# Two conditioned attention blocks, linear then softmax, over 64 sequences

A Trainium2 kernel in Tile, and a series of changes to it. Each change is traced through the code, then its result is given.

Setup loads the weights, transposes the small vectors and turns the conditioning input into per-layer scale and shift tiles. The 64 sequences go in 16 groups of four: `block0` applies linear attention and `block1` softmax attention, and `zip(*steps)` interleaves `block0` of group `g + 1` with `block1` of group `g`. TensorE multiplies and transposes into one-bank `mm` tiles and two-bank `s` tiles in PSUM, while VectorE, ScalarE and GpSimd normalize, exponentiate and evacuate into rotating SBUF tiles. The results are added into the `x` tiles, which `block1` stores to `out`. Semaphores derived from each tile's accesses order the engines, and a tile's slot is reused once its last accessor is done.

## The inputs

The reference program's inputs, by name, type and shape:

~~~text
x: float32 [64, 128, 512]
cond_2048: float32 [64, 1024]
mask_BxSx1_fk1: float32 [64, 128, 1]
mask_BxS_ff1: float32 [64, 128]
L0_cond_ln_w: float32 [512]
L0_cond_ln_b: float32 [512]
L0_cond_Wq: float32 [512, 512]
L0_cond_bq: float32 [512]
L0_cond_Wk: float32 [512, 512]
L0_cond_bk: float32 [512]
L0_cond_Wv: float32 [512, 512]
L0_cond_bv: float32 [512]
L0_cond_W_emb: float32 [1024, 1024]
L0_cond_b_emb: float32 [1024]
L0_cond_ln2_w: float32 [512]
L0_cond_ln2_b: float32 [512]
L0_cond_W_out: float32 [512, 512]
L0_cond_b_out: float32 [512]
L1_cond_norm_w: float32 [512]
L1_cond_norm_b: float32 [512]
L1_cond_q_w: float32 [512, 512]
L1_cond_q_b: float32 [512]
L1_cond_k_w: float32 [512, 512]
L1_cond_k_b: float32 [512]
L1_cond_v_w: float32 [512, 512]
L1_cond_v_b: float32 [512]
L1_cond_emb_w: float32 [1024, 1024]
L1_cond_emb_b: float32 [1024]
L1_cond_sb_norm_w: float32 [512]
L1_cond_sb_norm_b: float32 [512]
L1_cond_out_w: float32 [512, 512]
L1_cond_out_b: float32 [512]
~~~

## The kernel

This version passes the check below.

~~~python
from contextlib import ExitStack
import concourse.bass as bass
import concourse.tile as tile
from concourse import mybir
from concourse.masks import make_identity
from concourse._compat import with_exitstack
FP = mybir.dt.float32
AF = mybir.ActivationFunctionType
ALU = mybir.AluOpType
AX = mybir.AxisListType
PSUM = bass.MemoryType.PSUM
P = 128
G = 4
EPS = 1e-5
NEG = 1.0e6
_COLS = [
    ("L0_cond_ln_w", 4),
    ("L0_cond_ln_b", 4),
    ("L0_cond_bk", 4),
    ("L0_cond_ln2_w", 4),
    ("L0_cond_ln2_b", 4),
    ("L0_cond_b_emb", 8),
    ("L1_cond_norm_w", 4),
    ("L1_cond_norm_b", 4),
    ("L1_cond_q_b", 4),
    ("L1_cond_k_b", 4),
    ("L1_cond_sb_norm_w", 4),
    ("L1_cond_sb_norm_b", 4),
    ("L1_cond_emb_b", 8),
]
_ROWS = ["L0_cond_bq", "L0_cond_bv", "L0_cond_b_out", "L1_cond_v_b", "L1_cond_out_b"]
_MATS = [
    "L0_cond_Wk",
    "L0_cond_Wq",
    "L0_cond_Wv",
    "L0_cond_W_out",
    "L1_cond_q_w",
    "L1_cond_k_w",
    "L1_cond_v_w",
    "L1_cond_out_w",
]
@with_exitstack
def cond_blocks(ctx: ExitStack, tc: tile.TileContext, a: dict, out: bass.AP):
    nc = tc.nc
    x = a["x"]
    B, S, D = x.shape
    NC = D // P
    H0, D0 = 8, 64
    H1, D1 = 16, 32
    TE = a["cond_2048"].shape[1]
    NT = TE // P
    NG = B // G
    T = G * S
    const = ctx.enter_context(tc.tile_pool(name="const", bufs=1))
    wpool = ctx.enter_context(tc.tile_pool(name="weights", bufs=1))
    ps = ctx.enter_context(tc.tile_pool(name="ps", bufs=4, space=PSUM))
    ps2 = ctx.enter_context(tc.tile_pool(name="ps2", bufs=2, space=PSUM))
    xp = ctx.enter_context(tc.tile_pool(name="xp", bufs=8))
    def load_x(g):
        tiles = []
        for b in range(G):
            xt = xp.tile([P, D], FP, tag="x", name=f"x_{g}_{b}")
            nc.sync.dma_start(xt, x[g * G + b])
            tiles.append(xt)
        return tiles
    def mm_tile(name):
        return ps.tile([P, 512], FP, tag="mm", name=name)
    ident = const.tile([P, P], FP, name="ident")
    make_identity(nc, ident)
    mhalf = const.tile([P, 1], FP, name="mhalf")
    nc.gpsimd.memset(mhalf, -0.5)
    cond = {0: [None, None], 1: [None, None]}
    for layer in (0, 1):
        for i in range(2):
            cond[layer][i] = const.tile([P, NC, B], FP, name=f"cond{layer}{i}")
    mask0T = const.tile([P, B], FP, name="mask0T")
    mask1T = const.tile([P, B], FP, name="mask1T")
    ncols = sum(n for _, n in _COLS)
    cols = const.tile([P, ncols], FP, name="cols")
    col_at, at = {}, 0
    for name, n in _COLS:
        col_at[name] = at
        at += n
    def col(name, c):
        return cols[:, col_at[name] + c : col_at[name] + c + 1]
    def cols_of(name):
        return cols[:, col_at[name] : col_at[name] + NC]
    x_of = {0: load_x(0)}
    w = {}
    for name in _MATS:
        w[name] = wpool.tile([P, NC, D], FP, name=name)
    rows = {}
    for name in _ROWS:
        rows[name] = const.tile([P, D], FP, name=f"row_{name}")
    with tc.tile_pool(name="setup", bufs=1) as sp, tc.tile_pool(name="wemb", bufs=4) as wep:
        vrow = sp.tile([ncols, P], FP, name="vrow")
        for name, n in _COLS:
            nc.scalar.dma_start(
                vrow[col_at[name] : col_at[name] + n, :],
                a[name].rearrange("(c p) -> c p", p=P),
            )
        ce = sp.tile([B, TE], FP, name="ce")
        nc.scalar.dma_start(ce, a["cond_2048"])
        m0 = sp.tile([B, S], FP, name="m0")
        nc.scalar.dma_start(m0, a["mask_BxSx1_fk1"].rearrange("b s o -> b (s o)"))
        m1 = sp.tile([B, S], FP, name="m1")
        nc.scalar.dma_start(m1, a["mask_BxS_ff1"])
        for name in _MATS[:3]:
            nc.sync.dma_start(w[name], a[name].rearrange("(c p) f -> p c f", p=P))
        for name in _ROWS[:3]:
            nc.sync.dma_start(rows[name], a[name].partition_broadcast(P))
        wemb = {}
        for layer, name in ((0, "L0_cond_W_emb"), (1, "L1_cond_emb_w")):
            for kc in range(NT):
                wt = wep.tile([P, 2 * D], FP, tag="wemb", name=f"wemb_{layer}_{kc}")
                nc.scalar.dma_start(wt, a[name][kc * P : (kc + 1) * P, :])
                wemb[layer, kc] = wt
            if layer == 0:
                for name in _MATS[3:]:
                    nc.sync.dma_start(w[name], a[name].rearrange("(c p) f -> p c f", p=P))
                for name in _ROWS[3:]:
                    nc.sync.dma_start(rows[name], a[name].partition_broadcast(P))
        pt = mm_tile("ps_cols")
        nc.tensor.transpose(pt[:, :ncols], vrow, ident[:ncols, :ncols])
        nc.vector.tensor_copy(cols, pt[:, :ncols])
        pt = mm_tile("ps_masks")
        nc.tensor.transpose(pt[:, :B], m0, ident[:B, :B])
        nc.tensor.transpose(pt[:, B : 2 * B], m1, ident[:B, :B])
        nc.vector.tensor_copy(mask0T, pt[:, :B])
        nc.vector.tensor_copy(mask1T, pt[:, B : 2 * B])
        th = sp.tile([B, TE], FP, name="th")
        nc.scalar.activation(th, ce, AF.Tanh, scale=0.5)
        nc.gpsimd.tensor_scalar_mul(ce, ce, 0.5)
        nc.vector.scalar_tensor_tensor(th, th, 1.0, ce, ALU.add, ALU.mult)
        seT = sp.tile([P, NT, B], FP, name="seT")
        pt = mm_tile("ps_seT")
        for kc in range(NT):
            nc.tensor.transpose(
                pt[:, kc * B : (kc + 1) * B], th[:, kc * P : (kc + 1) * P], ident[:B, :B]
            )
        nc.vector.tensor_copy(seT.rearrange("p k b -> p (k b)"), pt[:, : NT * B])
        for layer, lw, lb, be in (
            (0, "L0_cond_ln2_w", "L0_cond_ln2_b", "L0_cond_b_emb"),
            (1, "L1_cond_sb_norm_w", "L1_cond_sb_norm_b", "L1_cond_emb_b"),
        ):
            pe = ps2.tile([P, 2, 512], FP, tag="s", name=f"ps_e{layer}")
            for kc in range(NT):
                for h in range(2):
                    nc.tensor.matmul(
                        pe[:B, h, :],
                        lhsT=seT[:, kc, :],
                        rhs=wemb[layer, kc][:, h * D : (h + 1) * D],
                        start=(kc == 0),
                        stop=(kc == NT - 1),
                    )
            eo = sp.tile([B, 2 * D], FP, tag="eo", name=f"eo{layer}")
            nc.scalar.copy(eo, pe[:B].rearrange("p h f -> p (h f)"))
            pt = mm_tile(f"ps_eT{layer}")
            for c in range(2 * NC):
                nc.tensor.transpose(
                    pt[:, c * B : (c + 1) * B], eo[:, c * P : (c + 1) * P], ident[:B, :B]
                )
            ca, cb = cond[layer]
            for c in range(NC):
                s1 = sp.tile([P, B], FP, tag="s1", name=f"s1_{layer}_{c}")
                s2 = sp.tile([P, B], FP, tag="s2", name=f"s2_{layer}_{c}")
                nc.vector.tensor_scalar(
                    s1, pt[:, c * B : (c + 1) * B], col(be, c), 1.0, ALU.add, ALU.add
                )
                nc.vector.tensor_scalar(
                    s2, pt[:, (NC + c) * B : (NC + c + 1) * B], col(be, NC + c), None, ALU.add
                )
                nc.vector.tensor_scalar(ca[:, c, :], s1, col(lw, c), 0.5, ALU.mult, ALU.mult)
                nc.vector.scalar_tensor_tensor(s2, s1, col(lb, c), s2, ALU.mult, ALU.add)
                nc.vector.tensor_scalar_mul(cb[:, c, :], s2, 0.5)
    p1 = ctx.enter_context(tc.tile_pool(name="p1", bufs=1))
    p2 = ctx.enter_context(tc.tile_pool(name="p2", bufs=2))
    sm = ctx.enter_context(tc.tile_pool(name="sm", bufs=4))
    NBD = 2
    abds = []
    for i in range(NBD):
        t = const.tile([P, NC, P], FP, name=f"abd{i}")
        nc.vector.memset(t, 0.0)
        abds.append(t)
    NV1 = 2
    v1s = []
    for i in range(NV1):
        t = const.tile([P, H1, D1 + 1], FP, name=f"v1_{i}")
        nc.vector.memset(t, 1.0)
        v1s.append(t)
    def normalized(dst, src, name):
        st = sm.tile([P, 6], FP, tag="st", name=f"st_{name}")
        nc.vector.bn_stats(st, src)
        mv = sm.tile([P, 2], FP, tag="mv", name=f"mv_{name}")
        nc.vector.bn_aggr(mv, st)
        r = sm.tile([P, 2], FP, tag="r", name=f"r_{name}")
        nc.gpsimd.tensor_scalar(r[:, 0:1], mv[:, 0:1], -1.0, 0.0, ALU.mult, ALU.add)
        nc.gpsimd.tensor_scalar(mv[:, 1:2], mv[:, 1:2], EPS, 1.0, ALU.add, ALU.mult)
        nc.gpsimd.tensor_tensor(r[:, 1:2], mv[:, 1:2], mhalf, ALU.pow)
        nc.gpsimd.tensor_scalar(dst, src, r[:, 0:1], r[:, 1:2], ALU.add, ALU.mult)
        return dst
    def to_features(src, name):
        pt = mm_tile(f"pt_{name}")
        for c in range(NC):
            cs = slice(c * P, (c + 1) * P)
            nc.tensor.transpose(pt[:, cs], src[:, cs], ident)
        return pt.rearrange("p (c t) -> p c t", c=NC)
    def by_chunk(ap):
        return ap.unsqueeze(2).to_broadcast([P, NC, P])
    def project_tokens(xT, wt, b, name):
        po = mm_tile(name)
        for c in range(NC):
            nc.tensor.matmul(
                po,
                lhsT=xT[:, c, b * P : (b + 1) * P],
                rhs=wt[:, c, :],
                start=(c == 0),
                stop=(c == NC - 1),
            )
        return po
    def project_features(xT, wt, m, name):
        po = mm_tile(name)
        for c in range(NC):
            nc.tensor.matmul(
                po,
                lhsT=wt[:, c, m * P : (m + 1) * P],
                rhs=xT[:, c, :],
                start=(c == 0),
                stop=(c == NC - 1),
            )
        return po
    def mask_bias(ap, g, tag):
        mk = (p1 if tag == "mk0" else p2).tile([P, T], FP, tag=tag, name=f"{tag}_{g}")
        nc.sync.dma_start(mk, ap[g * T : (g + 1) * T].partition_broadcast(P))
        nc.gpsimd.tensor_scalar(mk, mk, -1.0, NEG, ALU.add, ALU.mult)
        return mk
    def block_input(xT, x_b, b, name, lw, lb):
        xh = p2.tile([P, D], FP, tag="xh", name=f"xh{name}")
        pt = to_features(normalized(xh, x_b, f"x{name}"), f"x{name}")
        dst = xT[:, :, b * P : (b + 1) * P]
        nc.vector.tensor_tensor(dst, pt, by_chunk(cols_of(lw)), ALU.mult)
        nc.gpsimd.tensor_tensor(dst, dst, by_chunk(cols_of(lb)), ALU.add)
    def block_output(y, x_b, gb, layer, name, wt, brow):
        nc.gpsimd.tensor_tensor(x_b, x_b, rows[brow], ALU.add)
        pt = to_features(normalized(y, y, f"y{name}"), f"y{name}")
        ca, cb = cond[layer]
        gT = p2.tile([P, NC, P], FP, tag="gT", name=f"gT{name}")
        nc.vector.tensor_tensor(gT, pt, by_chunk(ca[:, :, gb]), ALU.mult)
        nc.gpsimd.tensor_tensor(gT, gT, by_chunk(cb[:, :, gb]), ALU.add)
        t = p2.tile([P, NC, P], FP, tag="tanh", name=f"tanh{name}")
        nc.scalar.activation(t, gT, AF.Tanh)
        nc.vector.scalar_tensor_tensor(gT, t, 1.0, gT, ALU.add, ALU.mult)
        po = project_tokens(gT, wt, 0, f"po{name}")
        nc.vector.tensor_tensor(x_b, po, x_b, ALU.add)
    def block0(xs, g):
        mk = mask_bias(a["mask_BxSx1_fk1"].rearrange("b s o -> (b s o)"), g, "mk0")
        xT = p1.tile([P, NC, T], FP, tag="xT0", name=f"xT0_{g}")
        for b in range(G):
            block_input(xT, xs[b], b, f"0_{g}_{b}", "L0_cond_ln_w", "L0_cond_ln_b")
        kT = p1.tile([P, NC, T], FP, tag="kT0", name=f"kT0_{g}")
        ksum = sm.tile([P, NC, G], FP, tag="ksum", name=f"ksum_{g}", bufs=2)
        for m in range(NC):
            pk = project_features(xT, w["L0_cond_Wk"], m, f"pk0_{g}_{m}")
            nc.vector.scalar_tensor_tensor(
                kT[:, m, :], pk, col("L0_cond_bk", m), mk, ALU.add, ALU.add
            )
            k3 = kT[:, m, :].rearrange("p (b t) -> p b t", b=G)
            mx = sm.tile([P, G], FP, tag="kmx", name=f"kmx_{g}_{m}")
            nc.vector.tensor_reduce(mx, k3, AX.X, ALU.max)
            nc.gpsimd.tensor_tensor(
                k3, k3, mx.unsqueeze(2).to_broadcast([P, G, P]), ALU.subtract
            )
            nc.scalar.activation(kT[:, m, :], kT[:, m, :], AF.Exp)
            nc.vector.tensor_reduce(ksum[:, m, :], k3, AX.X, ALU.add)
        nc.vector.reciprocal(ksum, ksum)
        yield
        for b in range(G):
            n = f"{g}_{b}"
            tok = slice(b * P, (b + 1) * P)
            pq = project_tokens(xT, w["L0_cond_Wq"], b, f"pq0_{n}")
            eq = p2.tile([P, D], FP, tag="eq", name=f"eq_{n}")
            nc.vector.tensor_tensor(eq, pq, rows["L0_cond_bq"], ALU.add)
            q3 = eq.rearrange("p (h d) -> p h d", h=H0)
            mx = sm.tile([P, H0], FP, tag="qmx", name=f"qmx_{n}")
            nc.vector.tensor_reduce(mx, q3, AX.X, ALU.max)
            nc.gpsimd.tensor_tensor(
                q3, q3, mx.unsqueeze(2).to_broadcast([P, H0, D0]), ALU.subtract
            )
            nc.scalar.activation(eq, eq, AF.Exp)
            rq = sm.tile([P, H0], FP, tag="rq", name=f"rq_{n}")
            nc.vector.tensor_reduce(rq, q3, AX.X, ALU.add)
            nc.vector.reciprocal(rq, rq)
            pv = project_tokens(xT, w["L0_cond_Wv"], b, f"pv0_{n}")
            v0 = p2.tile([P, D], FP, tag="v0", name=f"v0_{n}")
            nc.vector.tensor_tensor(v0, pv, rows["L0_cond_bv"], ALU.add)
            nc.scalar.activation(
                v0, v0, AF.Copy, scale=mask0T[:, g * G + b : g * G + b + 1]
            )
            ek = p2.tile([P, D], FP, tag="ek", name=f"ek_{n}")
            pt = mm_tile(f"ptk_{n}")
            for c in range(NC):
                nc.tensor.transpose(pt[:, c * P : (c + 1) * P], kT[:, c, tok], ident)
            nc.scalar.copy(ek, pt)
            eqT = p2.tile([P, D], FP, tag="eqT", name=f"eqT_{n}")
            pt = mm_tile(f"ptq_{n}")
            for c in range(NC):
                nc.tensor.transpose(
                    pt[:, c * P : (c + 1) * P], eq[:, c * P : (c + 1) * P], ident
                )
            nc.scalar.copy(eqT, pt)
            pa = mm_tile(f"pa_{n}")
            for c in range(NC):
                cs = slice(c * P, (c + 1) * P)
                nc.tensor.matmul(pa[:, cs], lhsT=ek[:, cs], rhs=v0[:, cs], start=True, stop=True)
            abd = abds[(g * G + b) % NBD]
            pa3 = pa.rearrange("p (c l) -> p c l", c=NC)
            for j in range(2):
                r = slice(j * D0, (j + 1) * D0)
                nc.vector.tensor_tensor(
                    abd[r, :, r],
                    pa3[r, :, r],
                    ksum[r, :, b : b + 1].to_broadcast([D0, NC, D0]),
                    ALU.mult,
                )
            py = mm_tile(f"py0_{n}")
            for c in range(NC):
                cs = slice(c * P, (c + 1) * P)
                nc.tensor.matmul(py[:, cs], lhsT=eqT[:, cs], rhs=abd[:, c, :], start=True, stop=True)
            y = p2.tile([P, D], FP, tag="y", bufs=3, name=f"y0_{n}")
            nc.vector.tensor_tensor(
                y.rearrange("p (h d) -> p h d", h=H0),
                py.rearrange("p (h d) -> p h d", h=H0),
                rq.unsqueeze(2).to_broadcast([P, H0, D0]),
                ALU.mult,
            )
            block_output(y, xs[b], g * G + b, 0, f"0_{n}", w["L0_cond_W_out"], "L0_cond_b_out")
            yield
    def block1(xs, g):
        mk = mask_bias(a["mask_BxS_ff1"].rearrange("b s -> (b s)"), g, "mk1")
        xT = p1.tile([P, NC, T], FP, tag="xT1", name=f"xT1_{g}")
        for b in range(G):
            block_input(xT, xs[b], b, f"1_{g}_{b}", "L1_cond_norm_w", "L1_cond_norm_b")
        qT = p1.tile([P, NC, T], FP, tag="qT1", name=f"qT1_{g}")
        kT = p1.tile([P, NC, T], FP, tag="kT1", name=f"kT1_{g}")
        for m in range(NC):
            for dst, wn, bn in ((qT, "L1_cond_q_w", "L1_cond_q_b"), (kT, "L1_cond_k_w", "L1_cond_k_b")):
                pj = project_features(xT, w[wn], m, f"pj_{wn}_{g}_{m}")
                nc.scalar.activation(dst[:, m, :], pj, AF.Identity, bias=col(bn, m))
        yield
        for b in range(G):
            n = f"{g}_{b}"
            tok = slice(b * P, (b + 1) * P)
            pv = project_tokens(xT, w["L1_cond_v_w"], b, f"pv1_{n}")
            v1 = v1s[(g * G + b) % NV1]
            vv = v1[:, :, 0:D1]
            nc.vector.tensor_tensor(
                vv,
                pv.rearrange("p (h l) -> p h l", h=H1),
                rows["L1_cond_v_b"].rearrange("p (h l) -> p h l", h=H1),
                ALU.add,
            )
            nc.scalar.activation(vv, vv, AF.Copy, scale=mask1T[:, g * G + b : g * G + b + 1])
            y = p2.tile([P, D], FP, tag="y", bufs=3, name=f"y1_{n}")
            y4 = y.rearrange("p (s r l) -> p r s l", r=4, l=D1)
            for j in range(2):
                pS = ps2.tile([P, 2, 512], FP, tag="s", name=f"pS_{n}_{j}")
                for s in range(NC):
                    for i in range(2):
                        r = slice((2 * j + i) * D1, (2 * j + i + 1) * D1)
                        nc.tensor.matmul(
                            pS[:, i, s * P : (s + 1) * P],
                            lhsT=qT[r, s, tok],
                            rhs=kT[r, s, tok],
                            start=True,
                            stop=True,
                        )
                ss = p2.tile([P, 8, P], FP, tag="ss", bufs=3, name=f"ss_{n}_{j}")
                nc.vector.tensor_tensor(
                    ss,
                    pS.rearrange("p i (s m) -> p (i s) m", m=P),
                    mk[:, tok].unsqueeze(1).to_broadcast([P, 8, P]),
                    ALU.add,
                )
                mx = sm.tile([P, 8], FP, tag="smx", name=f"smx_{n}_{j}")
                nc.vector.tensor_reduce(mx, ss, AX.X, ALU.max)
                nc.gpsimd.tensor_tensor(
                    ss, ss, mx.unsqueeze(2).to_broadcast([P, 8, P]), ALU.subtract
                )
                nc.scalar.activation(ss, ss, AF.Exp)
                pT = p2.tile([P, 8, P], FP, tag="pT", name=f"pT_{n}_{j}")
                for i in range(2):
                    pt = mm_tile(f"ptp_{n}_{j}_{i}")
                    for s in range(NC):
                        nc.tensor.transpose(pt[:, s * P : (s + 1) * P], ss[:, 4 * i + s, :], ident)
                    dst = pT[:, 4 * i : 4 * i + 4, :].rearrange("p s m -> p (s m)")
                    if i == 0:
                        nc.scalar.copy(dst, pt)
                    else:
                        nc.vector.tensor_copy(dst, pt)
                py = mm_tile(f"py1_{n}_{j}")
                py3 = py[:, : 8 * (D1 + 1)].rearrange("p (k l) -> p k l", k=8)
                for i in range(2):
                    for s in range(NC):
                        nc.tensor.matmul(
                            py3[:, 4 * i + s, :],
                            lhsT=pT[:, 4 * i + s, :],
                            rhs=v1[:, 4 * s + 2 * j + i, :],
                            start=True,
                            stop=True,
                        )
                rs = sm.tile([P, 8], FP, tag="rs", name=f"rs_{n}_{j}")
                nc.vector.reciprocal(rs, py3[:, :, D1 : D1 + 1].rearrange("p k o -> p (k o)"))
                nc.vector.tensor_tensor(
                    y4[:, 2 * j : 2 * j + 2, :, :],
                    py3[:, :, 0:D1].rearrange("p (i s) l -> p i s l", i=2),
                    rs.rearrange("p (i s) -> p i s", i=2).unsqueeze(3).to_broadcast([P, 2, NC, D1]),
                    ALU.mult,
                )
            block_output(y, xs[b], g * G + b, 1, f"1_{n}", w["L1_cond_out_w"], "L1_cond_out_b")
            nc.sync.dma_start(out[g * G + b], xs[b])
            yield
    for _ in block0(x_of[0], 0):
        pass
    for g in range(NG):
        steps = [block1(x_of.pop(g), g)]
        if g + 1 < NG:
            x_of[g + 1] = load_x(g + 1)
            steps.insert(0, block0(x_of[g + 1], g + 1))
        for _ in zip(*steps):
            pass
_INS = (
    ["x", "cond_2048", "mask_BxSx1_fk1", "mask_BxS_ff1", "L0_cond_W_emb", "L1_cond_emb_w"]
    + _MATS
    + _ROWS
    + [name for name, _ in _COLS]
)
_OUTS = [((64, 128, 512), "float32")]
def kernel(**inputs):
    import numpy as _np
    import concourse.bacc as _bacc
    import concourse.tile as _tile
    from concourse import mybir as _mybir
    from concourse.bass_utils import run_bass_kernel_spmd as _run
    nc = _bacc.Bacc("TRN2", target_bir_lowering=False, num_devices=1)
    arrays, args = {}, {}
    for name in _INS:
        v = _np.ascontiguousarray(inputs[name])
        arrays[f"in_{name}_dram"] = v
        args[name] = nc.dram_tensor(
            f"in_{name}_dram", v.shape, _mybir.dt.from_np(v.dtype), kind="ExternalInput"
        ).ap()
    outs = [
        nc.dram_tensor(f"out_{i}_dram", shape, _mybir.dt.from_np(_np.dtype(dtype)), kind="ExternalOutput").ap()
        for i, (shape, dtype) in enumerate(_OUTS)
    ]
    with _tile.TileContext(nc) as tc:
        cond_blocks(tc, args, *outs)
    r = _run(nc, [arrays], core_ids=[0])
    return r.results[0]["out_0_dram"]
~~~

## The check

Each version is built for the chip and then run in the instruction-level simulator with its race detector on. The run must end, and the outputs must be finite and agree with the reference within bounds. A version can fail by a data race (a PSUM bank conflict among them), a semaphore race, a deadlock, NaN or inf, wrong values, a read of memory that it has not written, or a refusal by the build. The simulator fills memory that was never written with NaN and refuses most reads of bytes that still belong to an earlier tile. Tile gives a tile its slot at its first write; tiles of one tag take their slots in the order in which the code first writes them, while other ready work may be reordered; a deadlock over slots is found when the kernel is built.

## Change 1, to the kernel above

~~~diff
--- before.py
+++ after.py
@@ -273,7 +273,7 @@
             nc.scalar.activation(kT[:, m, :], kT[:, m, :], AF.Exp)
             nc.vector.tensor_reduce(ksum[:, m, :], k3, AX.X, ALU.add)
         nc.vector.reciprocal(ksum, ksum)
-        yield
+        ys = []
         for b in range(G):
             n = f"{g}_{b}"
             tok = slice(b * P, (b + 1) * P)
~~~

The change replaces the first `yield` in `block0`, after the reciprocal of `ksum`, with an unused list `ys`. Two things are to be checked: whether the `xp` and `y` slots are released in an order that lets the first writes proceed as the code now issues them, and whether `zip(*steps)` resumes `block1` often enough that every `out[g * G + b]` is stored.

`load_x(g + 1)` takes four of the eight `xp` slots, and from `g` = 1 on those were last accessed in the steps of group `g - 1`, which the code has already issued. A `y` tile is last read by the four transposes of `to_features` in its own `block_output`, and that call stands before the next `y` is first written. Every release therefore precedes the first write that needs it, and the slots hold.

`block0` now has one `yield`, inside the loop over `b`, so it yields four times. `block1` yields five times: once after the projections and once for each `b`. `steps.insert(0, ...)` puts `block0` first. In round one `block1` issues its projections, and in rounds two to four it handles `b` = 0, 1, 2. In round five `block0` is exhausted, and `zip` ends without resuming `block1`.

The body for `b` = 3, with `nc.sync.dma_start(out[g * G + b], xs[b])`, is never issued for `g` = 0 to 14. Only `g` = 15 runs alone and completes. `out[3]`, `out[7]` and so on to `out[59]` are never written and hold NaN in the simulator.

Verdict: it produces NaN or inf.

Result: the version produced NaN or inf.

~~~text
output 0 (64, 128, 512): relative error nan (under 2e-2 is asked for); farthest at (3, 0, 0): nan for 1.7597293853759766; 983040 of 4194304 elements are not finite
~~~

## Change 2, to the kernel above

~~~diff
--- before.py
+++ after.py
@@ -64,7 +64,7 @@
             tiles.append(xt)
         return tiles
     def mm_tile(name):
-        return ps.tile([P, 512], FP, tag="mm", name=name)
+        return ps.tile([P, 512], FP, tag="m"+("1" if any(t in name for t in ("py1","pj_","pv1","ptp","po1","pt_y1","pt_x1")) else "0"), bufs=2, name=name)
     ident = const.tile([P, P], FP, name="ident")
     make_identity(nc, ident)
     mhalf = const.tile([P, 1], FP, name="mhalf")
@@ -244,10 +244,10 @@
         nc.gpsimd.tensor_tensor(x_b, x_b, rows[brow], ALU.add)
         pt = to_features(normalized(y, y, f"y{name}"), f"y{name}")
         ca, cb = cond[layer]
-        gT = p2.tile([P, NC, P], FP, tag="gT", name=f"gT{name}")
+        gT = p2.tile([P, NC, P], FP, tag="gT"+name[0], bufs=1, name=f"gT{name}")
         nc.vector.tensor_tensor(gT, pt, by_chunk(ca[:, :, gb]), ALU.mult)
         nc.gpsimd.tensor_tensor(gT, gT, by_chunk(cb[:, :, gb]), ALU.add)
-        t = p2.tile([P, NC, P], FP, tag="tanh", name=f"tanh{name}")
+        t = p2.tile([P, NC, P], FP, tag="tanh"+name[0], bufs=1, name=f"tanh{name}")
         nc.scalar.activation(t, gT, AF.Tanh)
         nc.vector.scalar_tensor_tensor(gT, t, 1.0, gT, ALU.add, ALU.mult)
         po = project_tokens(gT, wt, 0, f"po{name}")
@@ -326,7 +326,7 @@
             for c in range(NC):
                 cs = slice(c * P, (c + 1) * P)
                 nc.tensor.matmul(py[:, cs], lhsT=eqT[:, cs], rhs=abd[:, c, :], start=True, stop=True)
-            y = p2.tile([P, D], FP, tag="y", bufs=3, name=f"y0_{n}")
+            y = p2.tile([P, D], FP, tag="y0", bufs=2, name=f"y0_{n}")
             nc.vector.tensor_tensor(
                 y.rearrange("p (h d) -> p h d", h=H0),
                 py.rearrange("p (h d) -> p h d", h=H0),
@@ -360,7 +360,7 @@
                 ALU.add,
             )
             nc.scalar.activation(vv, vv, AF.Copy, scale=mask1T[:, g * G + b : g * G + b + 1])
-            y = p2.tile([P, D], FP, tag="y", bufs=3, name=f"y1_{n}")
+            y = p2.tile([P, D], FP, tag="y1", bufs=2, name=f"y1_{n}")
             y4 = y.rearrange("p (s r l) -> p r s l", r=4, l=D1)
             for j in range(2):
                 pS = ps2.tile([P, 2, 512], FP, tag="s", name=f"pS_{n}_{j}")
~~~

The change splits the `mm` PSUM tag into `m0` and `m1` with two slots each, and gives `gT`, `tanh` and `y` separate tags per layer. Two things are to be checked: whether the name test in `mm_tile` gives each layer's tiles slots that are released before their next first write, and whether the single `gT` and `tanh` slots are free of pending readers when rewritten.

Layer 1 names its `mm_tile` tiles with `pj_`, `pv1`, `ptp`, `py1`, `po1`, `pt_x1` or `pt_y1`. Setup and layer 0 names, such as `pk0_`, `pq0_`, `ptk_` and `pt_y0`, contain none of these strings. The two tags take two one-bank slots each, four banks beside the four of `ps2`. Within a tag each tile's readers are issued before the next tile is written: `ptp` is copied into `pT` before `py1`, and `py1` is read by the reciprocal and the multiply into `y4` before the next `ptp`. Each release precedes the write that waits for it, so no circle closes.

`name[0]` is `0` or `1`. `gT` is last read by the four matmuls of `project_tokens(gT, wt, 0, ...)`, and `t` by the `scalar_tensor_tensor` before them. The next tile of either tag is first written in that layer's next `block_output`, so one slot is enough. A `y0` or `y1` tile is last read by the transposes in its own `block_output`, before the next tile of its tag is written, so two slots hold.

`p2` now needs 60 KiB. With `const` 23.4, `weights` 64, `xp` 16, `p1` 42 and `sm` 1.1, the total is 206.5 KiB, within the 208 KiB usable per the Trainium skill, "SBUF — State Buffer".

Verdict: it passes the check.

Result: the version passed the check.

## Change 3, on top of change 2

~~~diff
--- before.py
+++ after.py
@@ -244,7 +244,7 @@
         nc.gpsimd.tensor_tensor(x_b, x_b, rows[brow], ALU.add)
         pt = to_features(normalized(y, y, f"y{name}"), f"y{name}")
         ca, cb = cond[layer]
-        gT = p2.tile([P, NC, P], FP, tag="gT"+name[0], bufs=1, name=f"gT{name}")
+        gT = p2.tile([P, NC, P], FP, tag="gT"+name[0], bufs=2, name=f"gT{name}")
         nc.vector.tensor_tensor(gT, pt, by_chunk(ca[:, :, gb]), ALU.mult)
         nc.gpsimd.tensor_tensor(gT, gT, by_chunk(cb[:, :, gb]), ALU.add)
         t = p2.tile([P, NC, P], FP, tag="tanh"+name[0], bufs=1, name=f"tanh{name}")
@@ -326,7 +326,7 @@
             for c in range(NC):
                 cs = slice(c * P, (c + 1) * P)
                 nc.tensor.matmul(py[:, cs], lhsT=eqT[:, cs], rhs=abd[:, c, :], start=True, stop=True)
-            y = p2.tile([P, D], FP, tag="y0", bufs=2, name=f"y0_{n}")
+            y = p2.tile([P, D], FP, tag="y", bufs=3, name=f"y0_{n}")
             nc.vector.tensor_tensor(
                 y.rearrange("p (h d) -> p h d", h=H0),
                 py.rearrange("p (h d) -> p h d", h=H0),
@@ -360,7 +360,7 @@
                 ALU.add,
             )
             nc.scalar.activation(vv, vv, AF.Copy, scale=mask1T[:, g * G + b : g * G + b + 1])
-            y = p2.tile([P, D], FP, tag="y1", bufs=2, name=f"y1_{n}")
+            y = p2.tile([P, D], FP, tag="y", bufs=3, name=f"y1_{n}")
             y4 = y.rearrange("p (s r l) -> p r s l", r=4, l=D1)
             for j in range(2):
                 pS = ps2.tile([P, 2, 512], FP, tag="s", name=f"pS_{n}_{j}")
@@ -374,7 +374,7 @@
                             start=True,
                             stop=True,
                         )
-                ss = p2.tile([P, 8, P], FP, tag="ss", bufs=3, name=f"ss_{n}_{j}")
+                ss = p2.tile([P, 8, P], FP, tag="ss", bufs=2, name=f"ss_{n}_{j}")
                 nc.vector.tensor_tensor(
                     ss,
                     pS.rearrange("p i (s m) -> p (i s) m", m=P),
~~~

The change gives each layer's `gT` tag two slots, returns `y` to one shared tag of three slots, and reduces `ss` to two. Two things are to be checked: whether the `y` slots shared by `block0` and `block1` come free for the first writes that need them, and whether each `ss` slot is released by its transposes before the tile two allocations later needs it.

In each round of `zip(*steps)` that has both blocks, the step of `block0` is issued before that of `block1`, so the first writes of `y` alternate `y0`, `y1` for each `b`. After its multiplies, a `y` tile is accessed by `bn_stats`, the in-place `tensor_scalar` and four transposes, all inside the `block_output` call of its own step. That call is issued before the next `y` is first written. With three slots, a first write can wait only for earlier `y` tiles, whose accessors all stand earlier in the code, so a slot comes free for it.

`ss` is written from `pS`, changed in place by the subtraction and `Exp`, and last read by eight transposes, two values of `i` times four of `s`. These precede the next `ss` in the code, so the tile two allocations later finds its slot released by instructions that do not depend on it.

For space, `gT` takes 8 KiB over two tags, `y` 6 and `ss` 8. `tanh` and the remaining tags take 36, so `p2` is 58 KiB and all pools sum to 204.5 of 208 KiB. Apart from that space, the second `gT` slot per layer loosens a wait.

Verdict: it passes the check.

Result: the version passed the check.

## Change 4, to the kernel above

This one passes the check and is taken as given; a later change starts from it.

~~~diff
--- before.py
+++ after.py
@@ -64,7 +64,7 @@
             tiles.append(xt)
         return tiles
     def mm_tile(name):
-        return ps.tile([P, 512], FP, tag="mm", name=name)
+        return ps.tile([P, 512], FP, tag="m"+("1" if any(t in name for t in ("py1","pj_","pv1","ptp","po1","pt_y1","pt_x1")) else "0"), bufs=2, name=name)
     ident = const.tile([P, P], FP, name="ident")
     make_identity(nc, ident)
     mhalf = const.tile([P, 1], FP, name="mhalf")
@@ -374,7 +374,7 @@
                             start=True,
                             stop=True,
                         )
-                ss = p2.tile([P, 8, P], FP, tag="ss", bufs=3, name=f"ss_{n}_{j}")
+                ss = p2.tile([P, 8, P], FP, tag="ss", bufs=2, name=f"ss_{n}_{j}")
                 nc.vector.tensor_tensor(
                     ss,
                     pS.rearrange("p i (s m) -> p (i s) m", m=P),
~~~

## Change 5, to the kernel above

~~~diff
--- before.py
+++ after.py
@@ -360,7 +360,7 @@
                 ALU.add,
             )
             nc.scalar.activation(vv, vv, AF.Copy, scale=mask1T[:, g * G + b : g * G + b + 1])
-            y = p2.tile([P, D], FP, tag="y", bufs=3, name=f"y1_{n}")
+            y = p2.tile([P, D], FP, tag="y1", bufs=2, name=f"y1_{n}")
             y4 = y.rearrange("p (s r l) -> p r s l", r=4, l=D1)
             for j in range(2):
                 pS = ps2.tile([P, 2, 512], FP, tag="s", name=f"pS_{n}_{j}")
~~~

The change moves the `y` tile of `block1` to its own tag `y1` with two slots, leaving three slots under `y` for `block0`. Two things are to be checked: whether each `y1` slot is released by the transposes in `block_output` before its next first write, and whether all the pools, with both tags in `p2`, fit in the SBUF bytes of a partition.

A `y1` tile is written by the two multiplies into `y4`, one per `j`. It is then normalized in place and last read by the four transposes of `to_features` inside `block_output`. That call ends before the next `b` of `block1` writes a new `y1`, so two slots are released in time.

`y` keeps three slots of 2 KiB for `block0`, and `y1` adds two more. `p2` then holds eight tags at 4 KiB (`mk1`, `xh`, `gT`, `tanh`, `eq`, `v0`, `ek`, `eqT`), `y` at 6, `y1` at 4, `ss` at 12 and `pT` at 8, which is 62 KiB. Ahead of it stand `const` with 23.4 KiB, `weights` with 8 × 8 = 64, `xp` with 16 and `p1` with 2 + 5 × 8 = 42. The sum is 207.4 KiB.

The Trainium skill, "SBUF — State Buffer", gives about 208 KiB usable: 224 less 16 of descriptor scratch. `sm` is the last pool, with nine tags of 128 bytes once each slot is padded to a multiple of 32 bytes, 1.125 KiB. Less than 0.6 KiB remains for it, so the build cannot place `sm`.

Verdict: the build refuses it.

Result: the version was refused by the build.

~~~text
ValueError: Not enough space for pool "sm" with 1.125 kb per partition, max_allocated=0 in MemoryType.SB. There was 0.4375 kb per partition left
  Pool allocated at kernel.py:178
  line 457, in kernel: cond_blocks(tc, args, *outs)
~~~

## Change 6, to the kernel above

~~~diff
--- before.py
+++ after.py
@@ -54,7 +54,7 @@
     const = ctx.enter_context(tc.tile_pool(name="const", bufs=1))
     wpool = ctx.enter_context(tc.tile_pool(name="weights", bufs=1))
     ps = ctx.enter_context(tc.tile_pool(name="ps", bufs=4, space=PSUM))
-    ps2 = ctx.enter_context(tc.tile_pool(name="ps2", bufs=2, space=PSUM))
+    ps2 = ctx.enter_context(tc.tile_pool(name="ps2", bufs=1, space=PSUM))
     xp = ctx.enter_context(tc.tile_pool(name="xp", bufs=8))
     def load_x(g):
         tiles = []
~~~

The change reduces the PSUM pool `ps2` from two buffers to one, so the tag `s` has a single slot. Two things are to be checked: whether the copy into `eo` can release the first layer's `pe` before the second layer's first matmul, and whether the add into `ss` can release each `pS` before the next `pS` is written.

`pe` of layer 0 is filled by two accumulation groups, `h` = 0 and 1, each in its own 2 KiB bank. Its only reader is `nc.scalar.copy(eo, ...)`. That copy needs the finished groups and the single `eo` slot, which is empty for layer 0. Nothing it needs comes from the second `pe`, so it runs and frees the slot. The first matmul of layer 1 stands later and waits for it.

After setup, only `block1` uses the tag `s`. Eight matmuls fill a `pS`, each with `start=True` on its own 128 columns. The Trainium skill, "PSUM — Partial Sum Buffer", states that such a start clears written-bits and leaves data, so finished columns survive. The sole reader is the `tensor_tensor` add into `ss`.

That add needs the mask tile and one of three `ss` slots, whose earlier occupant is last read by transposes issued before it. It needs nothing from the next `pS`, whose first matmul waits for the add. The two `j` halves give up their overlap in PSUM, and the order holds. The pools now take 4 + 2 of eight banks.

Verdict: it passes the check.

Result: the version passed the check.

## Change 7, on top of change 4

~~~diff
--- before.py
+++ after.py
@@ -235,7 +235,7 @@
         nc.gpsimd.tensor_scalar(mk, mk, -1.0, NEG, ALU.add, ALU.mult)
         return mk
     def block_input(xT, x_b, b, name, lw, lb):
-        xh = p2.tile([P, D], FP, tag="xh", name=f"xh{name}")
+        xh = p2.tile([P, D], FP, tag="xh"+name[0], name=f"xh{name}", bufs=2)
         pt = to_features(normalized(xh, x_b, f"x{name}"), f"x{name}")
         dst = xT[:, :, b * P : (b + 1) * P]
         nc.vector.tensor_tensor(dst, pt, by_chunk(cols_of(lw)), ALU.mult)
~~~

The change splits the tag `xh` in `block_input` into one tag per layer, `xh0` and `xh1`, with two slots each. Two things are to be checked: whether `p2` with the added slots fits in a partition's SBUF beside the other pools, and whether each `xh` slot is released by the transposes in `to_features` before the next tile of its tag is first written.

In the version it starts from, `p2` holds eight tags at 4 KiB, `y` at 6, `ss` at 8 and `pT` at 8, which is 54 KiB. `xh0` and `xh1` with two 2 KiB slots each replace one 4 KiB tag by 8 KiB, so `p2` becomes 58 KiB. With `const` 23.4, `weights` 64, `xp` 16, `p1` 42 and `sm` 1.1, the total is 204.5 KiB, below the 208 KiB usable in a partition.

`block_input` is called with names such as `0_{g}_{b}` and `1_{g}_{b}`, so `name[0]` selects the tag by layer. An `xh` tile is first written by the last `tensor_scalar` on GpSimd in `normalized`, and read by the four transposes of `to_features`. Those write a `pt` tile of `m0` or `m1`, which the multiply into `dst` empties.

All of this belongs to one call, and the next call of that layer starts after it in the code. The third `xh0` or `xh1` waits for transposes of the first, and those depend on nothing later. Each slot is therefore released before it is rewritten.

Verdict: it passes the check.

Result: the version passed the check.
